# A change to a kernel

A Trainium2 kernel in Tile for eight cores. Each change is traced through the code before it is run; then its result is given, and at the end why.

## The reference

~~~python
import numpy as np
import jax
import jax.numpy as jnp
def _softmax(x, axis=-1):
    return jax.nn.softmax(x, axis=axis)
def _gelu(x):
    return jax.nn.gelu(x, approximate=True)
def _silu(x):
    return jax.nn.silu(x)
def _sigmoid(x):
    return jax.nn.sigmoid(x)
def _layernorm(x, axis=-1, eps=1e-05):
    m = jnp.mean(x, axis=axis, keepdims=True)
    v = jnp.var(x, axis=axis, keepdims=True)
    return (x - m) / jnp.sqrt(v + eps)
def _scatter_add(tgt, idx, src, axis=0):
    return tgt.at[idx].add(src)
def _segment_sum(src, seg, n):
    return jax.ops.segment_sum(src, seg, n)
kernel_name = 'mk_seq_preln_d1_jaxref_r4_89ed1e'
def setup_float32(seed: int=0):
    np.random.seed(seed)
    _w = jnp.asarray
    def _L0_attn_setup():
        import jax, jax.numpy as jnp
        import numpy as np
        ALPHA = 1.2
        A = 1.0
        BANDWIDTH = 1.0
        D_INTRINSIC = 2
        SPHERE_RADIUS = 1.0
        NUM_HEADS = 16
        HIDDEN = 256
        HEAD_DIM = HIDDEN // NUM_HEADS
        EPS = 1e-07
        def _l2norm(t):
            n = jnp.sqrt(jnp.sum(t * t, axis=-1, keepdims=True))
            return t / jnp.maximum(n, 1e-12)
        key = jax.random.key(0)
        k1, k2, k3, k4, k5 = jax.random.split(key, 5)
        B, S = (2, 512)
        scale = 0.02
        return {'x': jax.random.normal(k1, (B, S, HIDDEN), dtype=jnp.float32), 'w_qkv': jax.random.normal(k2, (3 * HIDDEN, HIDDEN), dtype=jnp.float32) * scale, 'b_qkv': jnp.zeros((3 * HIDDEN,), dtype=jnp.float32), 'w_out': jax.random.normal(k3, (HIDDEN, HIDDEN), dtype=jnp.float32) * scale, 'b_out': jnp.zeros((HIDDEN,), dtype=jnp.float32)}
    _L0_attn_in = _L0_attn_setup()
    def _L0_ffn_setup():
        import jax, jax.numpy as jnp
        import numpy as np
        TOP_K = 2
        key = jax.random.key(0)
        ks = jax.random.split(key, 8)
        B, S, D = (2, 512, 256)
        N_r, N_s = (16, 2)
        u = jax.random.normal(ks[0], (B, S, D), dtype=jnp.float32)
        centroids = jax.random.normal(ks[1], (N_r, D), dtype=jnp.float32)
        expert_biases = jnp.zeros((N_r,), dtype=jnp.float32)
        Wr = jax.random.normal(ks[2], (N_r, D, D), dtype=jnp.float32) * (1.0 / np.sqrt(D))
        br = jax.random.normal(ks[3], (N_r, D), dtype=jnp.float32) * 0.01
        Ws = jax.random.normal(ks[4], (N_s, D, D), dtype=jnp.float32) * (1.0 / np.sqrt(D))
        bs = jax.random.normal(ks[5], (N_s, D), dtype=jnp.float32) * 0.01
        return {'u': u, 'centroids': centroids, 'expert_biases': expert_biases, 'Wr': Wr, 'br': br, 'Ws': Ws, 'bs': bs}
    _L0_ffn_in = _L0_ffn_setup()
    _d = {'L0_attn_x': _L0_attn_in['x'], 'L0_attn_w_qkv': _L0_attn_in['w_qkv'], 'L0_attn_b_qkv': _L0_attn_in['b_qkv'], 'L0_attn_w_out': _L0_attn_in['w_out'], 'L0_attn_b_out': _L0_attn_in['b_out'], 'L0_ffn_centroids': _L0_ffn_in['centroids'], 'L0_ffn_expert_biases': _L0_ffn_in['expert_biases'], 'L0_ffn_Wr': _L0_ffn_in['Wr'], 'L0_ffn_br': _L0_ffn_in['br'], 'L0_ffn_Ws': _L0_ffn_in['Ws'], 'L0_ffn_bs': _L0_ffn_in['bs']}
    _x0 = _d['L0_attn_x']
    _d['L0_attn_x'] = jax.random.normal(jax.random.fold_in(jax.random.key(0), 1), (2, 2048, 256), dtype=_x0.dtype)
    del _x0
    return _d
def reference_float32(L0_attn_x, L0_attn_w_qkv, L0_attn_b_qkv, L0_attn_w_out, L0_attn_b_out, L0_ffn_centroids, L0_ffn_expert_biases, L0_ffn_Wr, L0_ffn_br, L0_ffn_Ws, L0_ffn_bs):
    def _L0_attn_ref(x, w_qkv, b_qkv, w_out, b_out):
        import jax, jax.numpy as jnp
        import numpy as np
        ALPHA = 1.2
        A = 1.0
        BANDWIDTH = 1.0
        D_INTRINSIC = 2
        SPHERE_RADIUS = 1.0
        NUM_HEADS = 16
        HIDDEN = 256
        HEAD_DIM = HIDDEN // NUM_HEADS
        EPS = 1e-07
        def _l2norm(t):
            n = jnp.sqrt(jnp.sum(t * t, axis=-1, keepdims=True))
            return t / jnp.maximum(n, 1e-12)
        B, S, H = x.shape
        qkv = x @ w_qkv.T + b_qkv
        q, k, v = jnp.split(qkv, 3, axis=-1)
        to_heads = lambda t: t.reshape(B, S, NUM_HEADS, HEAD_DIM).transpose(0, 2, 1, 3)
        q = _l2norm(to_heads(q))
        k = _l2norm(to_heads(k))
        v = to_heads(v)
        cos = jnp.einsum('bhsd,bhtd->bhst', q, k)
        g_dist = jnp.arccos(jnp.clip(cos, -1.0 + EPS, 1.0 - EPS)) * SPHERE_RADIUS
        attn_score = (1.0 + g_dist / BANDWIDTH ** 0.5) ** (-D_INTRINSIC - ALPHA)
        n_r = jnp.sum(attn_score, axis=-1)
        n_c = jnp.sum(attn_score, axis=-2)
        k_tilde = (n_r ** (-A))[..., :, None] * attn_score * (n_c ** (-A))[..., None, :]
        probs = k_tilde / jnp.maximum(jnp.sum(k_tilde, axis=-1, keepdims=True), 1e-12)
        out = jnp.einsum('bhst,bhtd->bhsd', probs, v)
        out = out.transpose(0, 2, 1, 3).reshape(B, S, H)
        return out @ w_out.T + b_out
    def _L0_ffn_ref(u, centroids, expert_biases, Wr, br, Ws, bs):
        import jax, jax.numpy as jnp
        import numpy as np
        TOP_K = 2
        N_r = centroids.shape[0]
        N_s = Ws.shape[0]
        raw_scores = jnp.einsum('bsd,ed->bse', u, centroids)
        s = jax.nn.softmax(raw_scores + expert_biases, axis=-1)
        topk_vals, topk_idx = jax.lax.top_k(s, TOP_K)
        g_topk = jnp.sum(jax.nn.one_hot(topk_idx, N_r, dtype=s.dtype) * topk_vals[..., None], axis=-2)
        xe = jnp.einsum('bsd,eod->bseo', u, Wr) + br
        routed = jnp.einsum('bse,bseo->bso', g_topk, xe)
        shared = (jnp.einsum('bsd,eod->bso', u, Ws) + jnp.sum(bs, axis=0)) / N_s
        return u + routed + shared
    x = L0_attn_x
    x = x + _L0_attn_ref(_layernorm(x, axis=-1), L0_attn_w_qkv, L0_attn_b_qkv, L0_attn_w_out, L0_attn_b_out)
    x = x + _L0_ffn_ref(_layernorm(x, axis=-1), L0_ffn_centroids, L0_ffn_expert_biases, L0_ffn_Wr, L0_ffn_br, L0_ffn_Ws, L0_ffn_bs)
    return x
_drawn_inputs = setup_float32
def setup_float32(seed=0):
    import zlib
    import numpy as np
    out = dict(_drawn_inputs(seed))
    spreads = {'L0_attn_b_qkv': (0.0, 0.1),
     'L0_attn_b_out': (0.0, 0.1),
     'L0_ffn_expert_biases': (0.0, 0.8)}
    factors = {'L0_attn_w_qkv': 8.0, 'L0_ffn_br': 8.0, 'L0_ffn_bs': 8.0}
    for name, (base, spread) in spreads.items():
        noise = np.random.default_rng([zlib.crc32(name.encode()), seed]).standard_normal(out[name].shape)
        drawn = base * np.exp(spread * noise) if base else spread * noise
        out[name] = jnp.asarray(drawn.astype(out[name].dtype))
    for name, factor in factors.items():
        out[name] = (out[name] * factor).astype(out[name].dtype)
    return out
def setup_inputs():
    return {k: jnp.asarray(v).astype(jnp.bfloat16) for k, v in setup_float32(0).items()}
def reference(**inputs):
    out = reference_float32(**{k: v.astype(jnp.float32) for k, v in inputs.items()})
    return jax.tree.map(lambda v: v.astype(jnp.bfloat16), out)
~~~

## The kernel

This version passes the check below. Parts that the changes do not touch are left out, as marked.

~~~python
import contextlib
import concourse.bass as bass
from concourse import mybir
from concourse.masks import make_identity
AF = mybir.ActivationFunctionType
ALU = mybir.AluOpType
AX = mybir.AxisListType
F32 = mybir.dt.float32
BF = mybir.dt.bfloat16
W0, W1, WS, WK = 0.28515625, -0.07795442226014163, -0.35251475566331525, 0.016096759107270136
W4, W8, W16 = 0.310546875, 0.365234375, 0.10107421875
AY = 1.045
EPS_C = 2.0e-5
NH = 4
NT = 16
S = 2048
D = 256
def input_shard_spec():
    return {"L0_attn_x": ("core_a", None, None)}
def kernel(tc, ins, outs):
    nc = tc.nc
    x_d = ins["L0_attn_x"]
# ... lines 23 to 35 left out
    ):
# ... lines 37 to 41 left out
        att = contextlib.ExitStack()
        wk = att.enter_context(tc.sbuf_pool(name="work", bufs=2))
        p1s = contextlib.ExitStack()
        pro = p1s.enter_context(tc.sbuf_pool(name="pro", bufs=1))
        ET = mybir.EngineType
        man = contextlib.ExitStack()
        man.enter_context(tc.manual_schedule(engines={ET.PE, ET.Activation, ET.DVE, ET.Pool}))
        x_sb = pro.tile([128, 16, 256], BF, name="x_sb")
        xv = x_d[0].rearrange("(j p) d -> p j d", p=128)
        wq = pro.tile([64, 3, 256], BF, name="wq")
        nc.sync.dma_start(out=wq[:], in_=wqkv_d.rearrange("(a r) d -> r a d", a=3)[bass.ds(g * 64, 64), :, :])
        for q in range(4):
            (nc.scalar if q < 2 else nc.sync).dma_start(out=x_sb[:, q * 4:(q + 1) * 4, :], in_=xv[:, q * 4:(q + 1) * 4, :])
        bq = cp.tile([128, 3, 64], BF, name="bq")
        nc.sync.dma_start(out=bq[:], in_=bqkv_d.rearrange("(a r) -> a r", a=3)[:, bass.ds(g * 64, 64)].partition_broadcast(128))
        xTd = pro.tile([128, 2, 1024], BF, name="xTd")
        nc.sync.dma_start_transpose(out=xTd[:], in_=x_d[0][1024:2048, :])
        ebb = cp.tile([128, 16], BF, name="ebb")
        nc.sync.dma_start(out=ebb[:], in_=eb_d[:].partition_broadcast(128))
        brt = cp.tile([18, 256], BF, name="brt")
        nc.sync.dma_start(out=brt[0:16, :], in_=br_d[:, :])
        nc.sync.dma_start(out=brt[16:18, :], in_=bs_d[:, :])
        bot = cp.tile([1, 256], BF, name="bot")
        nc.sync.dma_start(out=bot[:], in_=bo_d[:].unsqueeze(0))
        xo = cp.tile([128, 4, 256], BF, name="xo")
        nc.sync.dma_start(
            out=xo[:], in_=x_d[0][bass.ds(g * 512, 512), :].rearrange("(i p) d -> p i d", p=128))
        ident = cp.tile([128, 128], BF, name="ident")
        make_identity(nc, ident[:])
        cmat = pro.tile([128, 2, 256], BF, name="cmat")
        nc.gpsimd.memset(cmat[:], -1.0 / 256)
        identf = cp.tile([128, 128], F32, name="identf")
        make_identity(nc, identf[:])
        epst = cp.tile([128, 2], F32, name="epst")
        nc.vector.memset(epst[:], 1e-5)
        AS, AK = WS * WS / 2, WK * WK / 2
        COEF = (-1.0, 1.0, W4, W8, W16)
        im0 = wk.tile([128, NT, 3, 64], BF, name="qkimg0", bufs=1)
        im1 = wk.tile([128, NT, 2, 64], BF, name="qkimg", bufs=1)
        for im, eng in ((im0, nc.vector), (im1, nc.gpsimd)):
            eng.memset(im[:, :, :, 49:64], 0.0)
            eng.memset(im[:, :, :, 16:17], 1.0)
            eng.memset(im[:, :, 1, 16:17], 0.0)
            eng.memset(im[:, :, 0, 49:50], W0 / W1)
            eng.memset(im[:, :, 1, 49:50], 1.0)
        idw = cp.tile([128, 3, 128], BF, name="idw")
        for i, w in enumerate((W4, W8, W16)):
            nc.gpsimd.tensor_scalar(out=idw[:, i, :], in0=ident[:], scalar1=w, scalar2=0.0, op0=ALU.mult, op1=ALU.add)
        for kd in range(2):
            nc.vector.tensor_scalar(out=cmat[:, kd, kd * 128:(kd + 1) * 128], in0=ident[:], scalar1=-1.0 / 256, scalar2=None, op0=ALU.add)
        one = cp.tile([128, 1], BF, name="one")
        nc.vector.memset(one[:], 1.0)
        sgn = cp.tile([128, 4], F32, name="sgn")
        nc.vector.memset(sgn[:], 1.0)
        nc.vector.memset(sgn[:, 0:2], -1.0)
        sel2 = cp.tile([128, 2, 128], BF, name="sel2")
        nc.gpsimd.memset(sel2[:], 0.0)
        for r in range(2):
            for c in range(2):
                nc.gpsimd.tensor_copy(sel2[64 * c:64 * c + 64, r, 64 * r:64 * r + 64], ident[64 * c:64 * c + 64, 64 * c:64 * c + 64])
        accs = []
        for i in range(6):
            accs.append(cp.tile([128, 4], F32, name=f"acc{i}"))
        vb = wk.tile([128, NH, NT, 5, 17], BF, name="vb", bufs=1)
        vps = []
        for i in range(2):
            vp = wk.tile([128, NT, 5, 32], BF, name=f"vp{i}", bufs=1)
            nc.gpsimd.memset(vp[:, :, :, 18:32], 0.0)
            vps.append(vp)
        for m, w in enumerate(COEF):
            nc.gpsimd.memset(vb[:, :, :, m, 16:17], w)
            for i in range(2):
                nc.gpsimd.memset(vps[i][:, :, m, 17:18], w)
        nc.scalar.activation(out=epst[0:1, 1:2], in_=epst[0:1, 0:1], func=AF.Sqrt)
        st = pro.tile([128, 16, 6], F32, name="st")
        mv = pro.tile([128, 16, 2], F32, name="mv")
        xT = pro.tile([128, 8, 2, 128], BF, name="xT")
        def xt(j, kd):
            return xT[:, j, kd, :] if j < 8 else xTd[:, kd, (j - 8) * 128:(j - 7) * 128]
        def x_t(q):
            px = I_px[q] = pc.tile([128, 1024], BF, name="px", tag="c")
            for jj in range(4):
                for kd in range(2):
                    o0 = (jj * 2 + kd) * 128
                    nc.tensor.transpose(px[:, o0:o0 + 128], x_sb[:, q * 4 + jj, kd * 128:(kd + 1) * 128], ident[:])
        def x_e(q):
            (nc.scalar.copy if q == 0 else nc.vector.tensor_copy)(xT[:, q * 4:(q + 1) * 4, :, :].rearrange("p j k t -> p (j k t)"), I_px[q][:])
        I_px = {}
        def x_stat(*js):
            for j in js:
                nc.vector.bn_stats(st[:, j, :], x_sb[:, j, :])
        def x_aggr(*js):
            for j in js:
                nc.vector.bn_aggr(mv[:, j, :], st[:, j, :])
        def x_stat_act(j):
            xj = pro.tile([128, 256], BF, name="xj", bufs=2)
            nc.scalar.activation(out=xj[:], in_=x_sb[:, j, :], func=AF.Copy, scale=-1.0 / 4096, accum_out=mv[:, j, 0:1])
            xj2 = pro.tile([128, 256], BF, name="xj2", bufs=2)
            nc.scalar.activation(out=xj2[:], in_=x_sb[:, j, :], func=AF.Square, scale=1.0 / 16, bias=mv[:, j, 0:1],
                                 accum_out=mv[:, j, 1:2])
        wraw = pro.tile([128, 2, 192], BF, name="wraw")
        wqT0 = pro.tile([128, 2, 2, 16], BF, name="wqT0")
        wqTr = pro.tile([128, 2, 160], BF, name="wqTr")
# ... lines 145 to 148 left out
        pw = pav.tile([128, 1024], BF, name="pw", tag="av")
# ... lines 150 to 157 left out
        pwc = pnc.tile([128, 1024], F32, name="pwc", tag="pn")
# ... lines 159 to 168 left out
        pq0 = pm_.tile([128, 512], F32, name="pq0", tag="m")
        def qk0(q):
            for j in range(q * 4, q * 4 + 4):
                for kd in range(2):
                    nc.tensor.matmul(pq0[:, j * 32:(j + 1) * 32], xt(j, kd),
                                     wqT0[:, kd, :, :].rearrange("p a c -> p (a c)"), start=(kd == 0), stop=(kd == 1))
        rstd = pro.tile([128, 16], F32, name="rstd")
        q0f = wk.tile([128, NT, 2, 16], F32, name="q0f", bufs=1)
        qkr = wk.tile([128, NT, 160], F32, name="qkr", bufs=1)
        HD = [dict() for _ in range(NH)]
        lo, hi = slice(0, NT // 2), slice(NT // 2, NT)
        def inv_std(js):
            nc.scalar.activation(out=rstd[:, js], in_=mv[:, js, 1], func=AF.Sqrt, bias=epst[:, 0:1])
        def inv_std_r(js):
            nc.vector.reciprocal(rstd[:, js], rstd[:, js])
        def q0_m(js):
            nc.vector.tensor_tensor(out=q0f[:, js, :, :], in0=pq0[:].rearrange("p (j a d) -> p j a d", j=NT, a=2)[:, js, :, :],
                                    in1=rstd[:, js].unsqueeze(2).unsqueeze(3).to_broadcast([128, NT // 2, 2, 16]), op=ALU.mult)
        def q0_a(js):
            (nc.vector if js is lo else nc.gpsimd).tensor_tensor(
                out=q0f[:, js, :, :], in0=q0f[:, js, :, :],
                in1=bq[:, 0:2, 0:16].unsqueeze(1).to_broadcast([128, NT // 2, 2, 16]), op=ALU.add)
        GR = ((0, 1, 2, 3, 4, 5), (6, 7, 15), (9, 10, 11, 12, 13, 14))
        def rest_cols(t, j):
            n = GR[t].index(j)
            return n // 3 * 512 + n % 3 * 160
        def rest_mm(t, js=None, ps=None):
            if ps is None:
                ps = pnc.tile([128, 1024], F32, name="pqr", tag="pn") if t != 1 else pav.tile([128, 512], F32, name="pqr", tag="av")
            for j in js or GR[t]:
                rest_one(ps, rest_cols(t, j), j)
            return ps
        def rest_one(ps, o0, j):
            for kd in range(2):
                nc.tensor.matmul(ps[:, o0:o0 + 160], xt(j, kd), wqTr[:, kd, :], start=(kd == 0), stop=(kd == 1))
        def rest_ev1(ps, o0, j):
            nc.scalar.activation(out=qkr[:, j, :], in_=ps[:, o0:o0 + 160], func=AF.Copy, scale=rstd[:, j:j + 1])
        def rest_ev(t, ps, *js):
            for j in js:
                rest_ev1(ps, rest_cols(t, j), j)
        def rest_dve(t, ps, j, n):
            o0 = rest_cols(t, j)
            nc.vector.tensor_tensor(out=qkr[:, j:j + n, :], in0=ps[:, o0:o0 + 160 * n].rearrange("p (j c) -> p j c", j=n),
                                    in1=rstd[:, j:j + n].unsqueeze(2).to_broadcast([128, n, 160]), op=ALU.mult)
        def qk_src(h):
            if h == 0:
                return q0f[:]
            return qkr[:, :, 0:96].rearrange("p j (a h d) -> p j a h d", a=2, h=3)[:, :, :, h - 1, :]
        ALL = slice(0, NT)
        def norm_a(h, js=ALL):
            if js.start == 0:
                HD[h]["sq"] = wk.tile([128, NT, 2, 16], F32, name="sq", bufs=1)
            t = qk_src(h)[:, js, :, :]
            if h == 0 and js.start > 0:
                nc.scalar.activation(out=HD[h]["sq"][:, js, :, :], in_=t, func=AF.Square)
                return
            (nc.vector if h == 0 else nc.gpsimd).tensor_tensor(out=HD[h]["sq"][:, js, :, :], in0=t, in1=t, op=ALU.mult)
        def norm_b(h, js):
            if js.start == 0:
                HD[h]["n2"] = wk.tile([128, NT, 2], F32, name="n2", bufs=1)
            n2 = HD[h]["n2"]
            nc.vector.tensor_reduce(out=n2[:, js, :], in_=HD[h]["sq"][:, js, :, :], axis=AX.X, op=ALU.add)
            if h == 0 or js.stop == NT:
                ms = js if h == 0 else ALL
                nc.vector.tensor_scalar(out=n2[:, ms, :], in0=n2[:, ms, :], scalar1=1e-24, scalar2=None, op0=ALU.max)
        def norm_c(h, js=ALL):
            n2 = HD[h]["n2"][:, js, :]
            nc.scalar.activation(out=n2, in_=n2, func=AF.Sqrt)
        def prep_r(h, js=ALL):
            n2 = HD[h]["n2"][:, js, :]
            nc.vector.reciprocal(n2, n2)
        def prep_a(h, js):
            H = HD[h]
            if js.start == 0:
                H["qn"] = wk.tile([128, NT, 2, 16], F32, name="qn", bufs=1)
            nj = js.stop - js.start
            nc.vector.tensor_tensor(out=H["qn"][:, js, :, :], in0=qk_src(h)[:, js, :, :],
                                    in1=H["n2"][:, js, :].unsqueeze(3).to_broadcast([128, nj, 2, 16]), op=ALU.mult)
        def v_terms(h, ms):
            for m in ms:
                nc.gpsimd.tensor_scalar(out=vb[:, h, :, m, 0:16], in0=qkr[:, :, 96 + h * 16:112 + h * 16],
                                        scalar1=COEF[m], scalar2=0.0, op0=ALU.mult, op1=ALU.add)
        snd = cp.tile([128, 8, 4, NH, 16], BF, name="snd")
        rcv = cp.tile([128, 8, 4, NH, 16], BF, name="rcv")
        def prep_b(h, js=ALL):
            (nc.vector if h == 0 else nc.gpsimd).tensor_copy((im1 if h else im0)[:, js, 0:2, 0:16], HD[h]["qn"][:, js, :, :])
        def prep_c(h, a, js=ALL):
            im = im1 if h else im0
            lo = (33, 17)[a]
            nc.vector.tensor_tensor(out=im[:, js, a, lo:lo + 16], in0=HD[h]["qn"][:, js, a, :], in1=im[:, js, a, 0:16], op=ALU.subtract)
        def prep_d(h, js=ALL):
            im = im1 if h else im0
            cpy = nc.gpsimd.tensor_copy if h else nc.vector.tensor_copy if js.start else nc.scalar.copy
            cpy(im[:, js, 0, 17:33], im[:, js, 0, 0:16])
            cpy(im[:, js, 1, 33:49], im[:, js, 1, 0:16])
        def prep_e(h, js):
            nc.gpsimd.tensor_copy(im0[:, js, 2, 0:49], im0[:, js, 0, 0:49])
        def prep_f(h):
            H = HD[h]
            kaug = H["kaug"] = wk.tile([128, NT, 17], BF, name="kaug")
            nc.gpsimd.tensor_scalar(out=kaug[:, :, 0:16], in0=H["qn"][:, :, 1, :], scalar1=W1, scalar2=0.0,
                                    op0=ALU.mult, op1=ALU.add)
            nc.gpsimd.memset(kaug[:, :, 16:17], W0)
        def images(h):
            H = HD[h]
            H["qk"] = wk.tile([128, S], BF, name="qkT")
            H["kq"] = wk.tile([128, S], BF, name="kqT")
            H["qsb"] = wk.tile([128, 1], BF, name="qsb")
        def prep_X(h):
            images(h)
            qk_, kq_ = HD[h]["qk"], HD[h]["kq"]
            nc.sync.dma_start_transpose(out=qk_[:].rearrange("p (j t) -> p j t", j=NT), in_=im1[:].rearrange("p j a d -> p (j a d)"))
            nc.sync.dma_start(out=kq_[0:50, :], in_=qk_[64:114, :])
            nc.sync.dma_start(out=kq_[64:113, :], in_=qk_[0:49, :])
        def qsum_p(h):
            H = HD[h]
            H["pqs"] = pm_.tile([128, 512], F32, name="pqs", tag="m")
            for j in range(NT):
                nc.tensor.matmul(H["pqs"][0:50, 0:1], (im1 if h else im0)[:, j, 0, 0:50], one[:], start=(j == 0), stop=(j == NT - 1))
        def qsum_e(h):
            nc.vector.tensor_scalar(out=HD[h]["qsb"][0:50, :], in0=HD[h]["pqs"][0:50, 0:1], scalar1=W1, scalar2=None, op0=ALU.mult)
        def prep_T(h, a, half):
            H = HD[h]
            if a == 0 and half == 0:
                images(h)
            pool, tag = (pc, "c") if half == 0 else ((pm_, "m"), (pav, "av"))[a]
            pt = H["pt", a, half] = pool.tile([128, 1024], BF, name="pt", tag=tag)[:, :]
            for jj in range(8):
                nc.tensor.transpose(pt[:, jj * 128:(jj + 1) * 128],
                                    im0[:, half * 8 + jj, a:a + 2, :].rearrange("p a d -> p (a d)"), ident[:])
        def prep_E(h, a, half):
            H = HD[h]
            pt = H["pt", a, half]
            dst = (H["qk"], H["kq"])[a]
            (nc.scalar.copy if half == 0 else nc.vector.tensor_copy)(dst[:, half * 1024:(half + 1) * 1024], pt)
        NI = NH * NT
        I = [dict() for _ in range(NI)]
        def qk(i, u):
            h, j = divmod(i, NT)
            ps = pc.tile([128, 1024], F32, name="ps", tag="c")
            I[i]["ps", u] = ps
            for v in range(2):
                n = u * 2 + v
                nc.tensor.matmul(ps[:, v * 512:(v + 1) * 512],
                                 HD[h][("kq", "qk")[v]][64 * v:64 * v + 49, j * 128:(j + 1) * 128],
                                 HD[h][("qk", "kq")[v]][64 * v:64 * v + 49, n * 512:(n + 1) * 512], start=True, stop=True)
        def act_s(i, u):
            if u == 0:
                I[i]["s"] = tp.tile([128, S], BF, name="s_t", bufs=6)
                I[i]["k"] = tp.tile([128, S], BF, name="k_t", bufs=6)
            nc.scalar.activation(out=I[i]["s"][:, u * 1024:(u + 1) * 1024], in_=I[i]["ps", u][:], func=AF.Sqrt,
                                 scale=-AS, bias=AS * (1 + EPS_C), accum_out=accs[i % 6][:, u:u + 1])
        def act_k(i, u):
            nc.scalar.activation(out=I[i]["k"][:, u * 1024:(u + 1) * 1024], in_=I[i]["ps", u][:], func=AF.Sqrt,
                                 scale=AK, bias=AK * (1 + EPS_C), accum_out=accs[i % 6][:, 2 + u:3 + u])
        def dve_y(i):
            y = I[i]["y4"] = tp.tile([128, S], BF, name="y", bufs=5)
            nc.vector.tensor_scalar(out=y[:], in0=I[i]["s"][:], scalar1=-AY / abs(WS), scalar2=1.0,
                                    op0=ALU.mult, op1=ALU.add)
        def dve_y2(i):
            y = I[i]["y4"]
            nc.vector.tensor_tensor(out=y[:], in0=y[:], in1=y[:], op=ALU.mult)
        def dve_y4(i):
            y = I[i]["y4"]
            nc.vector.tensor_tensor(out=y[:], in0=y[:], in1=y[:], op=ALU.mult)
        def dve_y8(i):
            y8 = I[i]["y8"] = tp.tile([128, S], BF, name="y8", bufs=4)
            nc.vector.tensor_tensor(out=y8[:], in0=I[i]["y4"][:], in1=I[i]["y4"][:], op=ALU.mult)
        def dve_first():
            y = I[0]["y4"] = tp.tile([128, S], BF, name="y", bufs=5)
            y8 = I[0]["y8"] = tp.tile([128, S], BF, name="y8", bufs=4)
            for u in range(2):
                sl = slice(u * 1024, (u + 1) * 1024)
                nc.vector.tensor_scalar(out=y[:, sl], in0=I[0]["s"][:, sl], scalar1=-AY / abs(WS), scalar2=1.0,
                                        op0=ALU.mult, op1=ALU.add)
                for t in (y, y, y8):
                    nc.vector.tensor_tensor(out=t[:, sl], in0=y[:, sl], in1=y[:, sl], op=ALU.mult)
        def pool_y16(i):
            y16 = I[i]["y16"] = tp.tile([128, S], BF, name="y16", bufs=4)
            for u in range(2):
                sl = slice(u * 1024, (u + 1) * 1024)
                nc.gpsimd.tensor_tensor(out=y16[:, sl], in0=I[i]["y8"][:, sl], in1=I[i]["y8"][:, sl], op=ALU.mult)
        def dve_y16(i):
            y16 = I[i]["y16"] = tp.tile([128, S], BF, name="y16", bufs=4)
            nc.vector.tensor_tensor(out=y16[:], in0=I[i]["y8"][:], in1=I[i]["y8"][:], op=ALU.mult)
        def ncsum(i, which):
            if which == 0:
                last = i == NI - 1
                I[i]["pn"] = (pc if last else pnc).tile([128, 2, 512], F32, name="pn", tag="c" if last else "pn")
# ... lines 358 to 366 left out
        def red(i):
            part = I[i]["part"] = wk.tile([128, 2], BF, name="part", bufs=3)
            pn = I[i]["pn"][:, :, 0:128]
            with nc.allow_low_precision(reason="partial column sums feed a bf16 matmul"):
                if True:
                    for r in range(2):
                        junk = wk.tile([128, 128], BF, name="junk")
                        nc.scalar.activation(out=junk[:], in_=pn[:, r, :], func=AF.Copy, accum_out=part[:, r:r + 1])
                else:
                    nc.vector.tensor_reduce(out=part[:], in_=pn, axis=AX.X, op=ALU.add)
        def selmm(i):
            h, j = divmod(i, NT)
            I[i]["sel"] = pm_.tile([128, 512], F32, name="sl", tag="m")
            o = I[i]["sel"][:, 0:1]
            nc.tensor.matmul(o, identf[:], I[i]["ncs"][:], start=True, stop=False)
            for r in range(2):
                nc.tensor.matmul(o, sel2[:, r, :], I[i]["part"][:, r:r + 1], start=False, stop=False)
            nc.tensor.matmul(o, HD[h]["kq"][0:50, j * 128:(j + 1) * 128], HD[h]["qsb"][0:50, :], start=False, stop=True)
        def small_a(i):
            j5 = wk.tile([128, 4], F32, name="j5")
            ncs = I[i]["ncs"] = wk.tile([128, 1], F32, name="ncs", bufs=4)
            nc.vector.scalar_tensor_tensor(out=j5[:], in0=accs[i % 6][:], scalar=1.0, in1=sgn[:], op0=ALU.mult,
                                           op1=ALU.mult, accum_out=ncs[:])
        def small_b(i, part):
            h, j = divmod(i, NT)
            if part == 0:
                I[i]["nct"] = wk.tile([128, 1], F32, name="nct", bufs=4)
                nc.vector.reciprocal(I[i]["nct"][:], I[i]["sel"][:, 0:1])
            else:
                nc.vector.tensor_scalar(out=vps[h % 2][:, j, :, 0:17], in0=vb[:, h, j, :, :], scalar1=I[i]["nct"][:],
                                        scalar2=None, op0=ALU.mult)
        def avmm(i):
            h, j = divmod(i, NT)
            if j == 0:
                HD[h]["av"] = pav.tile([128, 512], F32, name="av")
            av = HD[h]["av"]
            for m, key in enumerate(("s", "k", "y4", "y8", "y16")):
                t = I[i][key]
                for n in range(4):
                    nc.tensor.matmul(av[32 * n:32 * n + 32, :], vps[h % 2][:, j, m, :], t[:, n * 512:(n + 1) * 512],
                                     start=(j == 0 and m == 0), stop=False, tile_position=(0, 32 * n))
        def he_m(h):
            pmm = HD[h]["pmm"] = pm_.tile([128, 512], F32, name="pmm", tag="m")
            for j in range(NT):
                nc.tensor.matmul(pmm[0:17, 0:32], HD[h]["kaug"][:, j, :], vps[h % 2][:, j, 1, :], start=(j == 0),
                                 stop=(j == NT - 1))
        def he_me(h):
            H = HD[h]
            mh = H["mh"] = wk.tile([17, 32], BF, name="mh")
            ml = H["ml"] = wk.tile([17, 32], BF, name="ml")
            nc.vector.tensor_copy(mh[:], H["pmm"][0:17, 0:32])
            nc.vector.tensor_tensor(out=ml[:], in0=H["pmm"][0:17, 0:32], in1=mh[:], op=ALU.subtract)
        def he_lin(h):
            H = HD[h]
            for t, last in ((H["mh"], False), (H["ml"], True)):
                for n in range(4):
                    nc.tensor.matmul(H["av"][32 * n:32 * n + 32, :], t[:], H["qk"][0:17, n * 512:(n + 1) * 512],
                                     start=False, stop=last, tile_position=(0, 32 * n))
        def he_o(h):
            H = HD[h]
            H["ob"] = wk.tile([128, 512], F32, name="ob", bufs=1)
            nc.scalar.copy(H["ob"][:], H["av"][:])
        def he_t(h):
            H = HD[h]
            pt2 = H["pt2"] = pm_.tile([128, 512], F32, name="pt2", tag="m")
            for i in range(4):
                nc.tensor.transpose(pt2[:, i * 128:(i + 1) * 128], H["ob"][:, i * 128:(i + 1) * 128], identf[:])
        def he_te(h):
            H = HD[h]
            ot = H["ot"] = wk.tile([128, 4, 4, 32], F32, name="ot", bufs=1)
            nc.scalar.copy(ot[:].rearrange("p i n m -> p (i n m)"), H["pt2"][:])
        def he_d(h):
            ot = HD[h]["ot"]
            den = wk.tile([128, 4, 4], F32, name="den")
            nc.vector.scalar_tensor_tensor(out=den[:], in0=ot[:, :, :, 17], scalar=1e-12, in1=ot[:, :, :, 16],
                                           op0=ALU.mult, op1=ALU.max)
            nc.vector.reciprocal(den[:], den[:])
            (nc.vector if h == NH - 1 else nc.gpsimd).tensor_tensor(
                out=snd[:, bass.ds(b4, 4), :, h, :].rearrange("p n i d -> p i n d"),
                in0=ot[:, :, :, 0:16], in1=den[:].unsqueeze(3).to_broadcast([128, 4, 4, 16]), op=ALU.mult)
        wrT = wp.tile([128, 2, 16, 256], BF, name="wrT")
        wsr = wp.tile([128, 2, 2, 256], BF, name="wsr")
        wsT = wp.tile([128, 2, 256], BF, name="wsT")
        woT = wp.tile([128, 2, 256], BF, name="woT")
        cenT = wp.tile([128, 2, 16], BF, name="cenT")
        def w_dma(n):
            if n < 4:
                for e in range(n * 4, n * 4 + 4):
                    nc.sync.dma_start_transpose(out=wrT[:, :, e, :], in_=wr_d[e])
                return
            for e in range(2):
                nc.sync.dma_start_transpose(out=wsr[:, :, e, :], in_=ws_d[e])
            nc.sync.dma_start_transpose(out=woT[:], in_=wo_d[:, :])
            nc.sync.dma_start_transpose(out=cenT[:], in_=cen_d[:, :])
        def ws_sum():
            nc.gpsimd.tensor_tensor(out=wsr[:, :, 0, :], in0=wsr[:, :, 0, :], in1=wsr[:, :, 1, :], op=ALU.add)
        def ws_half():
            nc.gpsimd.tensor_scalar(out=wsT[:], in0=wsr[:, :, 0, :], scalar1=0.5, scalar2=0.0, op0=ALU.mult, op1=ALU.add)
        ones1 = cp.tile([1, 128], BF, name="ones1")
        def late_consts():
            nc.gpsimd.memset(ones1[:], 1.0)
            nc.gpsimd.memset(snd[:], 0.0)
        def v_add(js):
            nc.gpsimd.tensor_tensor(out=qkr[:, js, 96:160], in0=qkr[:, js, 96:160],
                                    in1=bq[:, 2, :].unsqueeze(1).to_broadcast([128, NT // 2, 64]), op=ALU.add)
        def qk_add(js):
            t = qkr[:, js, 0:96].rearrange("p j (a c) -> p j a c", a=2)
            nc.gpsimd.tensor_tensor(out=t, in0=t, in1=bq[:, 0:2, 16:64].unsqueeze(1).to_broadcast([128, NT // 2, 2, 48]), op=ALU.add)
# ... lines 475 to 490 left out
        wrm = pc.tile([128, 1024], F32, name="wrm", tag="c")
        def warm_up(n):
            for _ in range(n):
                nc.tensor.matmul(wrm[:, 0:512], ident[:], x_sb[:, 0:2, :].rearrange("p j d -> p (j d)"), start=True, stop=True)
# ... lines 495 to 536 left out
        rest_dve(2, p2, 9, 3)
        qk(0, 0)
        prep_T(0, 0, 1)
        prep_T(0, 1, 1)
        rest_mm(2, range(12, 15), p2)
        prep_E(0, 0, 1)
        prep_E(0, 1, 1)
        rest_dve(2, p2, 12, 3)
        qk_add(lo)
        v_add(hi)
        v_terms(0, range(5))
        prep_f(0)
        p1s.close()
        tp = att.enter_context(tc.sbuf_pool(name="tiles", bufs=1, reuse_waits="tile"))
        xp, xr, xe, xg, xl = {}, {}, {}, {}, {}
        def at(d, i, fn, *args):
            d.setdefault(i, []).append((fn, args))
        def run(d, i):
            for fn, args in d.pop(i, ()):
                fn(*args)
        def pe_then_read(i, p, e, *args):
            at(xp, i, p, *args)
            at(xr, i, e, *args)
        at(xg, 3, qk_add, hi)
        for h in range(NH):
            base = h * NT
            if h + 1 < NH:
                b0 = base if h else 3
                at(xg, b0 + 0, norm_a, h + 1)
                at(xe, b0 + 1, norm_b, h + 1, lo)
                at(xe, b0 + 2, norm_b, h + 1, hi)
                at(xr, b0 + 3, norm_c, h + 1)
                at(xe, b0 + 4, prep_r, h + 1)
                at(xe, b0 + 5, prep_a, h + 1, lo)
                at(xe, b0 + 7, prep_a, h + 1, hi)
                for m in range(5):
                    at(xg, base + 10 + m, v_terms, h + 1, (m,))
                at(xg, b0 + 8, prep_b, h + 1)
                at(xe, b0 + 8, prep_c, h + 1, 0)
                at(xe, b0 + 9, prep_c, h + 1, 1)
                at(xg, b0 + 9, prep_d, h + 1)
                at(xg, base + 15, prep_f, h + 1)
                at(xe, b0 + 10, prep_X, h + 1)
                pe_then_read(b0 + 12, qsum_p, qsum_e, h + 1)
            pe_then_read(base + NT + 3, he_m, he_me, h)
            at(xl, base + NT + 4, he_lin, h)
            at(xr, base + NT + 4, he_o, h)
            pe_then_read(base + NT + 5, he_t, he_te, h)
            at(xe, base + NT + 6, he_d, h)
        pe_then_read(1, qsum_p, qsum_e, 0)
        for n in range(5):
            at(xe, (2, 18, 20, 34, 36)[n], w_dma, n)
        at(xg, 48, ws_sum)
        at(xg, 51, ws_half)
        at(xg, 12, late_consts)
        if True:
            for i in range(NI + 8):
                def ok(lag):
                    return 0 <= i - lag < NI
                if ok(0):
                    qk(i, 1)
                    act_s(i, 0)
                    act_k(i, 0)
# ... lines 600 to 602 left out
                elif ok(1):
                    dve_y(i - 1)
                run(xg, i)
                if ok(2) and i - 2 < NI - 1:
                    pool_y16(i - 2)
                ts = [t for t in ((i - 3, i - 2) if i == NI + 1 else (i - 3,)) if 0 <= t < NI and i < NI + 2]
                late = i % NT == 6 and NT < i < NI
                for t in ts:
# ... lines 611 to 615 left out
                if ok(4):
                    small_b(i - 4, 0 if late else 2)
                run(xp, i)
                for t in ts:
# ... lines 620 to 652 left out
        def bank(name, dt=F32):
            return pe8.tile([128, 512 if dt == F32 else 1024], dt, name=name, tag="b")
# ... lines 655 to 660 left out
        at = cp2.tile([128, 4, 4, 64], BF, name="at")
        atT = cp2.tile([128, 4, 2, 128], BF, name="atT")
        x1 = cp2.tile([128, 4, 256], F32, name="x1")
        st2 = cp2.tile([128, 4, 6], F32, name="st2")
        mv2 = cp2.tile([128, 4, 2], F32, name="mv2")
        rs2 = cp2.tile([128, 4], F32, name="rs2")
        u32 = cp2.tile([128, 4, 256], F32, name="u32")
        uh = cp2.tile([128, 4, 256], BF, name="uh")
        ul = cp2.tile([128, 4, 256], BF, name="ul")
        xu = cp2.tile([128, 4, 256], F32, name="xu")
        uT = cp2.tile([128, 4, 2, 2, 128], BF, name="uT")
        pos = []
        for i in range(4):
            pos.append(bank("po")[:, 0:256])
            nc.tensor.matmul(pos[i], ones1[:], bot[:], start=True, stop=False)
            nc.tensor.matmul(pos[i], ident[:], xo[:, i, :], start=False, stop=False)
        for i in range(4):
            nc.vector.tensor_copy(at[:, i, :, :], rcv[:, bass.ds(b4, 4), i, :, :].rearrange("p r h d -> p r (h d)"))
        for i2, cpy in enumerate((nc.scalar.copy, nc.vector.tensor_copy)):
            pa = bank("pa", BF)
            for v in range(2):
                for kd in range(2):
                    o0 = v * 256 + kd * 128
                    nc.tensor.transpose(pa[:, o0:o0 + 128], at[:, i2 * 2 + v, kd * 2:kd * 2 + 2, :].rearrange("p r x -> p (r x)"),
                                        ident[:])
            cpy(atT[:, i2 * 2:i2 * 2 + 2, :, :].rearrange("p i k t -> p (i k t)"), pa[:, 0:512])
        for i in range(4):
            for kd in range(2):
                nc.tensor.matmul(pos[i], atT[:, i, kd, :], woT[:, kd, :], start=False, stop=(kd == 1))
            nc.vector.bn_stats(st2[:, i, :], pos[i])
            nc.vector.bn_aggr(mv2[:, i, :], st2[:, i, :])
# ... lines 692 to 696 left out
        def n_u(i):
            nc.vector.tensor_scalar(out=u32[:, i, :], in0=x1[:, i, :], scalar1=mv2[:, i, 0:1], scalar2=rs2[:, i:i + 1],
                                    op0=ALU.subtract, op1=ALU.mult)
            nc.scalar.copy(uh[:, i, :], u32[:, i, :])
        def n_l(i):
            (nc.gpsimd if i < 2 else nc.vector).tensor_tensor(out=ul[:, i, :], in0=u32[:, i, :], in1=uh[:, i, :], op=ALU.subtract)
        def n_xu(i):
            nc.gpsimd.tensor_tensor(out=xu[:, i, :], in0=x1[:, i, :], in1=u32[:, i, :], op=ALU.add)
        warm = bank("warm")
        def spin(n):
            for _ in range(n):
                nc.tensor.matmul(warm[:], ident[:], wrT[:, 0, 0:2, :].rearrange("p e o -> p (e o)"), start=True, stop=True)
        spin(7)
        for i in range(4):
            n_u(i)
        for i in (0, 1, 2, 3):
            n_l(i)
        for i in (0, 2, 1, 3):
            pu = bank("pu", BF)
            for l, t in enumerate((uh, ul)):
                for kd in range(2):
                    o0 = (l * 2 + kd) * 128
                    nc.tensor.transpose(pu[:, o0:o0 + 128], t[:, i, kd * 128:(kd + 1) * 128], ident[:])
            spin(1)
            (nc.scalar.copy if i < 2 else nc.vector.tensor_copy)(
                uT[:, i, :, :, :].rearrange("p l k t -> p (l k t)"), pu[:, 0:512])
        for i in range(4):
            n_xu(i)
        pr = bank("pr")
        dum = cp2.tile([1, 1], F32, name="dum")
        nc.scalar.activation(out=dum[:], in_=epst[0:1, 0:1], func=AF.Exp)
        for i in range(4):
            n = 0
            for l in range(2):
                for kd in range(2):
                    nc.tensor.matmul(pr[:, i * 16:(i + 1) * 16], uT[:, i, l, kd, :], cenT[:, kd, :],
                                     start=(n == 0), stop=(n == 3))
                    n += 1
        U = {}
        def unit_mm(k):
            i, b = divmod(k, 8)
            U[k] = bank("pe2")
            for kd in range(2):
                nc.tensor.matmul(U[k][:], uT[:, i, 0, kd, :], wrT[:, kd, 2 * b:2 * b + 2, :].rearrange("p e o -> p (e o)"),
                                 start=(kd == 0), stop=(kd == 1))
        for k in range(4):
            unit_mm(k)
        sc = cp2.tile([128, 4, 16], F32, name="sc")
        nc.vector.tensor_tensor(out=sc[:], in0=pr[:, 0:64].rearrange("p (i e) -> p i e", i=4),
                                in1=ebb[:].unsqueeze(1).to_broadcast([128, 4, 16]), op=ALU.add)
        m8 = cp2.tile([128, 4, 8], F32, name="m8")
        for i in range(4):
            nc.vector.max(out=m8[:, i, :], in_=sc[:, i, :])
        ex = cp2.tile([128, 4, 16], F32, name="ex")
        nc.vector.tensor_tensor(out=ex[:], in0=sc[:], in1=m8[:, :, 0:1].to_broadcast([128, 4, 16]), op=ALU.subtract)
        nc.scalar.activation(out=ex[:], in_=ex[:], func=AF.Exp)
        msk = cp2.tile([128, 4, 16], F32, name="msk")
        nc.vector.tensor_tensor(out=msk[:], in0=sc[:], in1=m8[:, :, 1:2].to_broadcast([128, 4, 16]), op=ALU.is_ge)
        den2 = cp2.tile([128, 4], F32, name="den2")
        nc.vector.tensor_reduce(out=den2[:], in_=ex[:], axis=AX.X, op=ALU.add)
        gate = cp2.tile([128, 4, 16], F32, name="gate")
        nc.vector.tensor_tensor(out=gate[:], in0=ex[:], in1=msk[:], op=ALU.mult)
        nc.vector.reciprocal(den2[:], den2[:])
        nc.vector.tensor_tensor(out=gate[:], in0=gate[:], in1=den2[:].unsqueeze(2).to_broadcast([128, 4, 16]), op=ALU.mult)
        gb = cp2.tile([128, 4, 16], BF, name="gb")
        nc.vector.tensor_copy(gb[:], gate[:])
        pg = bank("pg", BF)
        for i in range(4):
            nc.tensor.transpose(pg[0:16, i * 128:(i + 1) * 128], gb[:, i, :], ident[:])
        gT = cp2.tile([18, 512], BF, name="gT")
        nc.gpsimd.memset(gT[:], 0.5)
        for k in (4, 5, 6):
            unit_mm(k)
        acc = cp2.tile([128, 4, 2, 256], F32, name="acc2")
        yo = cp2.tile([128, 4, 256], BF, name="yo")
        bas = cp2.tile([128, 4, 256], F32, name="bas")
        tmps = [[] for _ in range(4)]
        def base_mm(i2):
            pb = pbs[i2] = bank("pb")[:].rearrange("p (v o) -> p v o", v=2)
            for v in range(2):
                i = i2 * 2 + v
                for kd in range(2):
                    nc.tensor.matmul(pb[:, v, :], uT[:, i, 0, kd, :], wsT[:, kd, :], start=(kd == 0), stop=False)
                nc.tensor.matmul(pb[:, v, :], gT[:, i * 128:(i + 1) * 128], brt[:], start=False, stop=True)
        pbs = {}
        def base_ev(i2):
            nc.scalar.copy(bas[:, i2 * 2:i2 * 2 + 2, :].rearrange("p i o -> p (i o)"), pbs[i2].rearrange("p i o -> p (i o)"))
        def scaled(out, k, q):
            i, b = divmod(k, 8)
            nc.scalar.activation(out=out, in_=U[k][:, q * 256:(q + 1) * 256], func=AF.Copy, scale=gate[:, i, b * 2 + q:b * 2 + q + 1])
        def added(out, k, q, old):
            i, b = divmod(k, 8)
            nc.vector.scalar_tensor_tensor(out=out, in0=U[k][:, q * 256:(q + 1) * 256], scalar=gate[:, i, b * 2 + q:b * 2 + q + 1],
                                           in1=old, op0=ALU.mult, op1=ALU.add)
        ON_ACT = ((0, 2, 4, 6), (0, 2, 4, 5, 7), (1, 3, 4, 6, 7), (1, 3, 4, 6, 7))
        begun = {}
        def unit_ev(k):
            i, b = divmod(k, 8)
            if b in ON_ACT[i]:
                t = wk2.tile([128, 2, 256], BF, name="tmp", bufs=10)
                for q in range(2):
                    scaled(t[:, q, :], k, q)
                n = tmps[i]
                n.append(t)
                if len(n) in (2, 3) and i < 3:
                    nc.gpsimd.tensor_tensor(out=n[0][:], in0=n[0][:], in1=t[:], op=ALU.add)
# ... lines 803 to 808 left out
        nf = cp2.tile([128, 4, 256], F32, name="nf")
# ... lines 810 to 823 left out
        ev = [cp2.tile([128, 8, 256], BF, name=f"ev{i}") for i in range(4)]
# ... lines 825 to 827 left out
        def gather(i):
            gsem = cc.sems[i]
            inc = cc.remote_dma_broadcast_einops(ev[i][:], yo[:, i, :], remote_sem=gsem, repeat="R p f -> S p R f")
            cc.wait_inc(gsem, inc, acquire=[ev[i][:]])
            nc.sync.dma_start(out=outv[:, :, i, :], in_=ev[i][:])
# ... lines 833 to 854 left out
~~~

## The check

Each version is built for the chip and then run in the instruction-level simulator with its race detector on. The run must end, and the outputs must be finite and agree with the reference within bounds. A version can fail by a data race, a semaphore race, a deadlock, NaN or inf, wrong values, a read of memory that it has not written, or a refusal by the build. The simulator fills memory that was never written with NaN and refuses most reads of bytes that still belong to an earlier tile. Tile gives a tile its slot at its first write; tiles of one tag take their slots in the order in which the code first writes them, while other ready work may be reordered; a deadlock over slots is found when the kernel is built. The race detector takes semaphore waits and drains, with what follows from them, as order. Queue order serves between TensorE's matmuls and transposes, except in the row-tile case below; on another engine it does not order a compute instruction's write after an earlier compute instruction's read, whatever the distance. It also counts as data races, when nothing orders them, two engines on one PSUM bank and 32-partition quadrant, reads included; two matmuls from different row tiles of one tiling mode into one bank and quadrant; and two Pool instructions in which different Q7 cores both read or both write the same 16 partitions, the cores being counted from each operand's start partition. A wait on an engine's compute instruction covers its earlier compute instructions. Most reads of SBUF or PSUM bytes last written under another tensor's name are refused, padding included.

## Change 1, to the kernel above

~~~diff
--- before.py
+++ after.py
@@ -77,13 +77,14 @@
         AS, AK = WS * WS / 2, WK * WK / 2
         COEF = (-1.0, 1.0, W4, W8, W16)
         im0 = wk.tile([128, NT, 3, 64], BF, name="qkimg0", bufs=1)
-        im1 = wk.tile([128, NT, 2, 64], BF, name="qkimg", bufs=1)
-        for im, eng in ((im0, nc.vector), (im1, nc.gpsimd)):
+        im1 = [im0] + [wk.tile([128, NT, 2, 64], BF, name=f"qkimg{n}", bufs=1) for n in (1, 2)]
+        im1.append(im1[1])
+        for im, eng in ((im0, nc.vector), (im1[1], nc.gpsimd), (im1[2], nc.gpsimd)):
             eng.memset(im[:, :, :, 49:64], 0.0)
             eng.memset(im[:, :, :, 16:17], 1.0)
             eng.memset(im[:, :, 1, 16:17], 0.0)
-            eng.memset(im[:, :, 0, 49:50], W0 / W1)
-            eng.memset(im[:, :, 1, 49:50], 1.0)
+            eng.memset(im[:, :, 0, 49:51], W0 / W1)
+            eng.memset(im[:, :, 1, 49:51], 1.0)
         idw = cp.tile([128, 3, 128], BF, name="idw")
         for i, w in enumerate((W4, W8, W16)):
             nc.gpsimd.tensor_scalar(out=idw[:, i, :], in0=ident[:], scalar1=w, scalar2=0.0, op0=ALU.mult, op1=ALU.add)
@@ -251,24 +252,18 @@
         snd = cp.tile([128, 8, 4, NH, 16], BF, name="snd")
         rcv = cp.tile([128, 8, 4, NH, 16], BF, name="rcv")
         def prep_b(h, js=ALL):
-            (nc.vector if h == 0 else nc.gpsimd).tensor_copy((im1 if h else im0)[:, js, 0:2, 0:16], HD[h]["qn"][:, js, :, :])
+            (nc.vector if h == 0 else nc.gpsimd).tensor_copy(im1[h][:, js, 0:2, 0:16], HD[h]["qn"][:, js, :, :])
         def prep_c(h, a, js=ALL):
-            im = im1 if h else im0
+            im = im1[h]
             lo = (33, 17)[a]
             nc.vector.tensor_tensor(out=im[:, js, a, lo:lo + 16], in0=HD[h]["qn"][:, js, a, :], in1=im[:, js, a, 0:16], op=ALU.subtract)
         def prep_d(h, js=ALL):
-            im = im1 if h else im0
+            im = im1[h]
             cpy = nc.gpsimd.tensor_copy if h else nc.vector.tensor_copy if js.start else nc.scalar.copy
             cpy(im[:, js, 0, 17:33], im[:, js, 0, 0:16])
             cpy(im[:, js, 1, 33:49], im[:, js, 1, 0:16])
         def prep_e(h, js):
             nc.gpsimd.tensor_copy(im0[:, js, 2, 0:49], im0[:, js, 0, 0:49])
-        def prep_f(h):
-            H = HD[h]
-            kaug = H["kaug"] = wk.tile([128, NT, 17], BF, name="kaug")
-            nc.gpsimd.tensor_scalar(out=kaug[:, :, 0:16], in0=H["qn"][:, :, 1, :], scalar1=W1, scalar2=0.0,
-                                    op0=ALU.mult, op1=ALU.add)
-            nc.gpsimd.memset(kaug[:, :, 16:17], W0)
         def images(h):
             H = HD[h]
             H["qk"] = wk.tile([128, S], BF, name="qkT")
@@ -277,14 +272,14 @@
         def prep_X(h):
             images(h)
             qk_, kq_ = HD[h]["qk"], HD[h]["kq"]
-            nc.sync.dma_start_transpose(out=qk_[:].rearrange("p (j t) -> p j t", j=NT), in_=im1[:].rearrange("p j a d -> p (j a d)"))
+            nc.sync.dma_start_transpose(out=qk_[:].rearrange("p (j t) -> p j t", j=NT), in_=im1[h][:].rearrange("p j a d -> p (j a d)"))
             nc.sync.dma_start(out=kq_[0:50, :], in_=qk_[64:114, :])
             nc.sync.dma_start(out=kq_[64:113, :], in_=qk_[0:49, :])
         def qsum_p(h):
             H = HD[h]
             H["pqs"] = pm_.tile([128, 512], F32, name="pqs", tag="m")
             for j in range(NT):
-                nc.tensor.matmul(H["pqs"][0:50, 0:1], (im1 if h else im0)[:, j, 0, 0:50], one[:], start=(j == 0), stop=(j == NT - 1))
+                nc.tensor.matmul(H["pqs"][0:50, 0:1], im1[h][:, j, 0, 0:50], one[:], start=(j == 0), stop=(j == NT - 1))
         def qsum_e(h):
             nc.vector.tensor_scalar(out=HD[h]["qsb"][0:50, :], in0=HD[h]["pqs"][0:50, 0:1], scalar1=W1, scalar2=None, op0=ALU.mult)
         def prep_T(h, a, half):
@@ -408,20 +403,20 @@
         def he_m(h):
             pmm = HD[h]["pmm"] = pm_.tile([128, 512], F32, name="pmm", tag="m")
             for j in range(NT):
-                nc.tensor.matmul(pmm[0:17, 0:32], HD[h]["kaug"][:, j, :], vps[h % 2][:, j, 1, :], start=(j == 0),
+                nc.tensor.matmul(pmm[0:51, 0:32], im1[h][:, j, 1, 0:51], vps[h % 2][:, j, 1, :], start=(j == 0),
                                  stop=(j == NT - 1))
         def he_me(h):
             H = HD[h]
-            mh = H["mh"] = wk.tile([17, 32], BF, name="mh")
-            ml = H["ml"] = wk.tile([17, 32], BF, name="ml")
-            nc.vector.tensor_copy(mh[:], H["pmm"][0:17, 0:32])
-            nc.vector.tensor_tensor(out=ml[:], in0=H["pmm"][0:17, 0:32], in1=mh[:], op=ALU.subtract)
+            mh = wk.tile([51, 32], BF, name="mh")
+            mx = H["mx"] = wk.tile([51, 32], BF, name="mx")
+            nc.vector.tensor_scalar(out=mh[:], in0=H["pmm"][0:51, 0:32], scalar1=W1, scalar2=identf[0:51, 50:51],
+                                    op0=ALU.mult, op1=ALU.mult)
+            nc.vector.scalar_tensor_tensor(out=mx[:], in0=H["pmm"][0:51, 0:32], scalar=W1, in1=mh[:], op0=ALU.mult, op1=ALU.subtract)
         def he_lin(h):
             H = HD[h]
-            for t, last in ((H["mh"], False), (H["ml"], True)):
-                for n in range(4):
-                    nc.tensor.matmul(H["av"][32 * n:32 * n + 32, :], t[:], H["qk"][0:17, n * 512:(n + 1) * 512],
-                                     start=False, stop=last, tile_position=(0, 32 * n))
+            for n in range(4):
+                nc.tensor.matmul(H["av"][32 * n:32 * n + 32, :], H["mx"][:], H["qk"][0:51, n * 512:(n + 1) * 512],
+                                 start=False, stop=True, tile_position=(0, 32 * n))
         def he_o(h):
             H = HD[h]
             H["ob"] = wk.tile([128, 512], F32, name="ob", bufs=1)
@@ -545,7 +540,6 @@
         qk_add(lo)
         v_add(hi)
         v_terms(0, range(5))
-        prep_f(0)
         p1s.close()
         tp = att.enter_context(tc.sbuf_pool(name="tiles", bufs=1, reuse_waits="tile"))
         xp, xr, xe, xg, xl = {}, {}, {}, {}, {}
@@ -575,7 +569,6 @@
                 at(xe, b0 + 8, prep_c, h + 1, 0)
                 at(xe, b0 + 9, prep_c, h + 1, 1)
                 at(xg, b0 + 9, prep_d, h + 1)
-                at(xg, base + 15, prep_f, h + 1)
                 at(xe, b0 + 10, prep_X, h + 1)
                 pe_then_read(b0 + 12, qsum_p, qsum_e, h + 1)
             pe_then_read(base + NT + 3, he_m, he_me, h)
@@ -711,13 +704,12 @@
             n_u(i)
         for i in (0, 1, 2, 3):
             n_l(i)
-        for i in (0, 2, 1, 3):
+        for i in (0, 2, 3, 1):
             pu = bank("pu", BF)
             for l, t in enumerate((uh, ul)):
                 for kd in range(2):
                     o0 = (l * 2 + kd) * 128
                     nc.tensor.transpose(pu[:, o0:o0 + 128], t[:, i, kd * 128:(kd + 1) * 128], ident[:])
-            spin(1)
             (nc.scalar.copy if i < 2 else nc.vector.tensor_copy)(
                 uT[:, i, :, :, :].rearrange("p l k t -> p (l k t)"), pu[:, 0:512])
         for i in range(4):
@@ -759,7 +751,7 @@
         nc.vector.reciprocal(den2[:], den2[:])
         nc.vector.tensor_tensor(out=gate[:], in0=gate[:], in1=den2[:].unsqueeze(2).to_broadcast([128, 4, 16]), op=ALU.mult)
         gb = cp2.tile([128, 4, 16], BF, name="gb")
-        nc.vector.tensor_copy(gb[:], gate[:])
+        nc.gpsimd.tensor_copy(gb[:], gate[:])
         pg = bank("pg", BF)
         for i in range(4):
             nc.tensor.transpose(pg[0:16, i * 128:(i + 1) * 128], gb[:, i, :], ident[:])
~~~

### Trace

1. The diff in order.
 - `im1` becomes the list [im0, qkimg1, qkimg2, qkimg1]; the one-columns at 49 widen to 49:51.
 - `prep_b`, `prep_c`, `prep_d`, `prep_X` and `qsum_p` index `im1[h]`. `prep_f` and `kaug` go, with both calls.
 - `he_m` takes `im1[h][:, j, 1, 0:51]` as stationary operand, with output `pmm[0:51, 0:32]` (tag "m").
 - `he_me` writes `mh` and `mx`, both [51, 32] BF, using `identf[0:51, 50:51]`. `he_lin` does one pass per column tile over `qk[0:51]`.
 - The `pu` loop runs 0, 2, 3, 1 without `spin(1)`. The `gb` copy moves to Pool.

2. Names and tags. Could qkimg1 and qkimg2 share one slot, with `bufs=1`, and block each other? `vp0` and `vp1` are made from one variable with `name=f"vp{i}"`, `bufs=1`, and both are memset up front and stay live, so the tag follows the name. The two new tiles therefore have separate slots. `im1.append(im1[1])` gives head 3 the tile of head 1, and head 2 has its own.

3. Contents of columns 0:51, slot a=0: 0:16 q hi (`prep_b`), 16 is 1.0, 17:33 q hi (`prep_d`), 33:49 q lo (`prep_c`, lo=33), 49 and 50 W0/W1. Slot a=1: 0:16 k hi, 16 is 0.0, 17:33 k lo, 33:49 k hi, 49 and 50 are 1.0. Every column has a writer under that tile's name. The memsets 49:64 and then 49:51 run on one engine; their overlap is one that Tile tracks, so the later value stands.

4. Does column 50 upset existing users? `qk` contracts rows 0:49 and 64:113. `qsum_p` takes 0:50, `selmm` uses `kq[0:50]`, and the DMA to `kq_[0:50]` takes rows 64:114, which are a=1 columns 0 to 49. None includes column 50.

5. Who writes row 50 of `H["qk"]`, newly read by `he_lin`? For h=0, `prep_T` with a=0 transposes `im0[..., 0:2, :]`, all 128 columns, and `prep_E` copies all 128 partitions for both halves. For h≥1, `prep_X` transposes all 128 columns of `im1[h]`. Row 50 is W0/W1 in both cases.

6. Arithmetic. `pmm` rows: 0:16 Σk_hi·v', 16 zero, 17:33 Σk_lo·v', 33:49 Σk_hi·v', 49 and 50 Σv'. `mh` is W1·pmm times the identity column: zero for rows 0 to 49, bf16(W1Σv') at row 50. `mx` = W1·pmm − mh: rows 0 to 48 scaled moments, row 49 bf16(W1Σv'), row 50 the rounding remainder. Against `qk`: W1(q_hi·k_hi + q_hi·k_lo + q_lo·k_hi) plus (W0/W1)·W1Σv', the constant restored from high and low parts. The formula is the old one, with more of the q·k product kept.

7. Does bf16 W0/W1 spoil it? The ratio is about −3.65799; near there bf16 steps by 1/64, giving −3.65625. The effective W0 is 0.28502 instead of 0.28516, a shift of 1.35e-4 per score. At right angles a score is (2.571)^-3.2 ≈ 0.049, so the shift is about 0.3%. It enters the numerator column and column 16, the denominator, alike, and `selmm` already carries that same constant through `qsb`. The moments in single bf16 add up to 2^-8 of the linear term. After normalisation and the 0.02-scale `w_out` both are small beside a bf16 output; a routing flip from them is unlikely.

8. Lifetimes. `he_m(0)` at 19 reads im0, whose columns are written only for head 0. `he_m(1)` runs at 16+19=35; `prep_b(3)` rewrites qkimg1 at 32+8=40. `he_m(2)` at 51 reads qkimg2, with no later writer; `he_m(3)` at 67 reads qkimg1. The PE read at 35 precedes the Pool write at 40 in program order, and Tile's tracked write-after-read makes Pool wait on PE. All waits point backward, so no cycle forms. In the old code one `im1` would have been overwritten at 24, before 35; the second buffer serves that.

9. Operands. Matmul stationary [128, 51], output 51 partitions from 0, 32 columns: one bank. `he_lin`: K=51 at partition 0 on both sides, M=32 at `tile_position=(0, 32*n)`, the column matching the output partition. Row position is 0 everywhere, as in `avmm`, so no second row tile enters that bank. Each 32n quadrant had its own `start` at j=0, m=0, and accumulates here. `he_me` has one PSUM tensor input per DVE instruction; `identf[0:51, 50:51]` is an F32 pointer scalar on partition 0. The Trainium skill's PSUM page limits VectorE to one PSUM tensor input, which holds.

10. Same-engine read after write: `mx` reads `mh` on DVE just after it is written. The skill's VectorE page says the DRAIN does not protect that; Tile's dependency on tile `mh` supplies the semaphore, as for `y` in `dve_y2`.

11. Space, in bytes per partition, small tiles rounded to 32. wk: images 6144+8192, vb 10880, vp 10240, q0f 2048, qkr 10240, sq 2048, n2 128, qn 2048, qkT and kqT 16384, small tiles 1376 (mh, mx, den, junk, part and the rest), ob and ot 4096: 73824. tiles: 25·4096=102400. wp: 20544. Printed cp at one buffer: 14272. Sum 211040 against about 208 KiB (about 212,800), so about 1,800 are left. The growth is 4096−1088=3008. The pool openings and some lines are left out, so a hidden tile above about 1,800 cannot be excluded; nothing printed exceeds the limit.

12. Does removing `kaug` drop a needed wait? It was read only by `he_m`; its successor depends on im tiles, whose writers Tile tracks.

13. FFN tail. Each `pu` is a fresh bank of tag "b"; order 0, 2, 3, 1 still writes all four `uT[:, i]` before `pr` reads them. `spin` wrote only `warm`, whose values no printed line reads. Slot waits fall on earlier tiles (`pos`, `pa`), whose readers come earlier. Lines 692 to 696 are unseen.

14. `gb` on Pool: SBUF F32 to SBUF BF, no PSUM operand. `gate` comes from DVE and the PE transposes read `gb`; both edges are between engines and tracked. The Pool's next printed instruction is the `gT` memset, other bytes, and nothing before `gb` waits on that.

15. Weighing: no ordering or value fault turned up. The riskiest new access is the reuse of qkimg1 by head 3, closed by `he_m(1)` at 35 preceding `prep_b(3)` at 40 with a tracked wait. The remaining doubt is the SBUF margin of about 2 KB, then the tolerance for bf16 moments. The forecast is a pass.

Verdict before the run: it passes the check (chance of passing: 85 in 100).

### Result

The version passed the check.

## Why change 1 passed

A near version gave wrong values:

~~~text
AssertionError: relative error 3.759398e-02 > 2e-2
assert 0.03759397935582397 < 0.02
~~~

From that version to this one (the hunks that bear on the fault; 2 others are left out):

~~~diff
--- before.py
+++ after.py
@@ -78,6 +78,7 @@
         COEF = (-1.0, 1.0, W4, W8, W16)
         im0 = wk.tile([128, NT, 3, 64], BF, name="qkimg0", bufs=1)
-        im1 = wk.tile([128, NT, 2, 64], BF, name="qkimg", bufs=1)
-        for im, eng in ((im0, nc.vector), (im1, nc.gpsimd)):
+        im1 = [im0] + [wk.tile([128, NT, 2, 64], BF, name=f"qkimg{n}", bufs=1) for n in (1, 2)]
+        im1.append(im1[1])
+        for im, eng in ((im0, nc.vector), (im1[1], nc.gpsimd), (im1[2], nc.gpsimd)):
             eng.memset(im[:, :, :, 49:64], 0.0)
             eng.memset(im[:, :, :, 16:17], 1.0)
@@ -252,11 +253,11 @@
         rcv = cp.tile([128, 8, 4, NH, 16], BF, name="rcv")
         def prep_b(h, js=ALL):
-            (nc.vector if h == 0 else nc.gpsimd).tensor_copy((im1 if h else im0)[:, js, 0:2, 0:16], HD[h]["qn"][:, js, :, :])
+            (nc.vector if h == 0 else nc.gpsimd).tensor_copy(im1[h][:, js, 0:2, 0:16], HD[h]["qn"][:, js, :, :])
         def prep_c(h, a, js=ALL):
-            im = im1 if h else im0
+            im = im1[h]
             lo = (33, 17)[a]
             nc.vector.tensor_tensor(out=im[:, js, a, lo:lo + 16], in0=HD[h]["qn"][:, js, a, :], in1=im[:, js, a, 0:16], op=ALU.subtract)
         def prep_d(h, js=ALL):
-            im = im1 if h else im0
+            im = im1[h]
             cpy = nc.gpsimd.tensor_copy if h else nc.vector.tensor_copy if js.start else nc.scalar.copy
             cpy(im[:, js, 0, 17:33], im[:, js, 0, 0:16])
@@ -403,5 +404,5 @@
             pmm = HD[h]["pmm"] = pm_.tile([128, 512], F32, name="pmm", tag="m")
             for j in range(NT):
-                nc.tensor.matmul(pmm[0:51, 0:32], (im1 if h else im0)[:, j, 1, 0:51], vps[h % 2][:, j, 1, :], start=(j == 0),
+                nc.tensor.matmul(pmm[0:51, 0:32], im1[h][:, j, 1, 0:51], vps[h % 2][:, j, 1, :], start=(j == 0),
                                  stop=(j == NT - 1))
         def he_me(h):
~~~

The place most likely to break is the new late read in `he_m`. It takes `im1[h][:, j, 1, 0:51]` at iteration `base + NT + 3`: 19, 35, 51 and 67 for heads 0 to 3. The next head's images are written much earlier: `prep_b` runs at 11, 24 and 40 for heads 1, 2 and 3.

The near version kept one `im1` for heads 1 to 3. There `he_m(1)` at 35 read images that `prep_b(2)`, `prep_c` and `prep_d` had rewritten from 24, and `he_m(2)` at 51 read head 3's images, written from 40. Each time another head's k was combined with this head's `vps[h % 2]` and `qk`. Tile orders these accesses as the program states them, so the data is simply the wrong head's: no race, only `relative error 3.759398e-02 > 2e-2`. Heads 0 and 3 were unaffected, as were the Σv' rows 49 and 50.

`for n in (1, 2)` with `im1.append(im1[1])` prevents this. Head 2 gets its own tile, and head 3 rewrites head 1's at 40, after the read at 35. The kernel before the change kept this data in `kaug`, filled from `qn`. The deciding rule, from the code: a tile must stay unrewritten in program order until the last read of the data it holds.

On a chip. No chip run of this version is shown, and a pass in the simulator leaves that open.

The trace in hindsight. The forecast was right. Step 8 decided it: its iterations 19, 35, 51, 67 and the rewrites at 24 and 40 recount correctly, and its remark that a single `im1` "would have been overwritten at 24, before 35" is the near version's fault. The sum of 211040 bytes in step 11, with about 1,800 left and 3008 of growth, also recounts.

Step 11 rested on pool openings that are left out, and step 13 on unseen lines 692 to 696 and an unprinted buffer count. The pass settles these doubts and that of step 7: the space suffices, the unseen lines hide no fault that the check finds, and the rounding of W0/W1 and of the bf16 moments in step 7 stays within the bound.

To carry over. When a late read is moved from a private copy to a working tile that later heads reuse, list the iteration of each head's last read and of each rewrite of that tile, and check that every rewrite comes later.
